# A change to a kernel

A Trainium2 kernel in raw Bass. Each change is traced through the code before it is run; then its result is given, and at the end why.

## The inputs

From the reference program:

~~~python
kernel_name = 'mk_conv_seq_d2_conv_nchw384_r4_236d52'
~~~

The reference program's inputs, by name, type and shape:

~~~text
x: float32 [32, 96, 16, 16]
L0_conv_qkv_w: float32 [96, 288]
L0_conv_qkv_b: float32 [288]
L0_conv_proj_w: float32 [96, 96]
L0_conv_proj_b: float32 [96]
L0_conv_rel_bias: float32 [225, 12]
L0_conv_norm1_g: float32 [96]
L0_conv_norm1_b: float32 [96]
L0_conv_norm2_g: float32 [96]
L0_conv_norm2_b: float32 [96]
L0_conv_fc1_w: float32 [96, 384]
L0_conv_fc1_b: float32 [384]
L0_conv_fc2_w: float32 [384, 96]
L0_conv_fc2_b: float32 [96]
L1_conv_ln_g: float32 [96, 16, 16]
L1_conv_ln_b: float32 [96, 16, 16]
L1_conv_wq_p: float32 [8, 12, 12]
L1_conv_bq_p: float32 [8, 12]
L1_conv_wq_d: float32 [96, 1, 3, 3]
L1_conv_bq_d: float32 [96]
L1_conv_wk_p: float32 [8, 12, 12]
L1_conv_bk_p: float32 [8, 12]
L1_conv_wk_d: float32 [96, 1, 3, 3]
L1_conv_bk_d: float32 [96]
L1_conv_wv_p: float32 [8, 12, 12]
L1_conv_bv_p: float32 [8, 12]
L1_conv_wv_d: float32 [96, 1, 3, 3]
L1_conv_bv_d: float32 [96]
L1_conv_alpha: float32 [8]
L1_conv_w_f: float32 [96, 96]
L1_conv_b_f: float32 [96]
~~~

## The kernel

This version passes the check below. Parts that the changes do not touch are left out, as marked.

~~~python
from contextlib import ExitStack
import numpy as np
import concourse.bass as bass
from concourse import mybir
ALU = mybir.AluOpType
ACT = mybir.ActivationFunctionType
AX_X = mybir.AxisListType.X
F32 = mybir.dt.float32
B, C, H, W = 32, 96, 16, 16
N = H * W
HEADS, HD = 12, 8
WS, SS = 8, 4
WN = WS * WS
GROUP = 4
NG = HEADS // GROUP
PAIRS = 2
HP = HEADS // 2
BANK_HP = 512 // 128
SC = HEADS * WN
VC = HD + 1
HID = 4 * C
# ... lines 22 to 38 stand in the diff
        return
    engine.wait_ge(semaphore, count)
def led_image_loop(engine, step, tail=1, between=None):
    step(-2, -1, 0)
    if between:
        between()
    step(-1, -1, 1)
    image_loop(engine, step, tail)
def image_loop(engine, step, tail=1, lead=1, between=None, start=0):
    for half in range(lead):
        for par in range(2):
            if half * 2 + par >= start:
                step(half * 2 + par, half, par)
        if between:
            between(half)
    with engine.Fori(lead, B // 2 - tail) as i:
        step(i * 2, i, 0)
        step(i * 2 + 1, i, 1)
    for half in range(B // 2 - tail, B // 2):
        step(half * 2, half, 0)
        step(half * 2 + 1, half, 1)
def real(t):
    return not isinstance(t, int) or 0 <= t < B
def up_to(t):
    return min(t + 1, B) if isinstance(t, int) else t + 1
def past(t):
    return isinstance(t, int) and t >= B
def is_image(t, other):
    return isinstance(t, int) and t == other
def build(nc, a):
    ctx = ExitStack()
    with ctx:
        def sb(name, shape, dt=F32):
            return ctx.enter_context(nc.sbuf_tensor(name, shape, dt))
        def sem(name):
            return ctx.enter_context(nc.semaphore(name))
        stream = sb("stream", [C, B * N])
        ident = sb("ident", [128, 128])
        center = sb("center", [C, C])
        average = sb("average", [C, C])
        w = {name: sb(name, shape) for name, shape in (
# ... lines 80 to 93 stand in the diff
            mlp(nc, p2, sem, stream, mixed, stats, center, average, w)
        with ExitStack() as p3:
            channel_attention(nc, p3, sem, stream, mixed, stats, ident, average, w, a["c_stack_ones"], a["out"])
def grid(ap, width=W):
    return ap.rearrange("p (r c) -> p r c", c=width)
def windows(ap):
    return ap.rearrange("p (a w r c) -> p a w r c", a=2, w=2, r=WS)
def weight_loads(a, w):
    def column(name, k=0, n=C):
        return a[name][k * n:(k + 1) * n].rearrange("(c a) -> c a", a=1)
    loads = [
        (w["fc1"][:, :], a["L0_conv_fc1_w"]),
        (w["fc2"][:, :, :], a["L0_conv_fc2_w"].rearrange("(k p) c -> p k c", p=128)),
        (w["fc2_b"][:, :], column("L0_conv_fc2_b")),
        (w["norm2_g"][:, :], column("L0_conv_norm2_g")),
# ... lines 109 to 136 stand in the diff
        return ctx.enter_context(nc.psum_tensor(name, [128, count, 512], F32))
    head_mask = sb("head_mask", [C, GROUP])
    shift_mask = sb("shift_mask", [128, PAIRS, WN])
    rel_rows = sb("rel_rows", [128, WN, HEADS])
    bias = sb("bias", [128, PAIRS, SC])
    w_in = sb("w_in", [C, 3 * C])
# ... lines 143 to 154 left out
    normed = sb("normed", [C, N])
# ... lines 156 to 159 left out
    peak = sb("peak", [128, PAIRS, HEADS])
# ... lines 161 to 173 left out
    ps_v = ps_b[:, 0, 0:PAIRS * C].rearrange("p (w c) -> p w c", c=C)
# ... lines 175 to 177 left out
    normalising_in = sem("normalising_in")
    consts_in = sem("consts_in")
    second_in = sem("second_in")
    rel_in = sem("rel_in")
    set_up = sem("set_up")
    pe_set = sem("pe_set")
    zeroed = sem("zeroed")
    x_landed = [sem("x_landed0"), sem("x_landed1")]
    s = {n: sem(n) for n in (
# ... lines 187 to 195 left out
    def _(sp):
        def column(name):
            return a[name].rearrange("(c a) -> c a", a=1)
        normalising = ((center[:, :], a["c_center"]), (average[:, :], a["c_average"]))
# ... lines 200 to 204 left out
        second = ((shift_mask[:, :, :], a["c_shift_mask"]), (ident[:, :], a["c_ident"]),
                  (w_proj[:, :], a["L0_conv_proj_w"]), (cols[:, 5:6], column("L0_conv_proj_b")))
        assert (len(first), len(second)) == (FIRST, SECOND)
        late = weight_loads(a, w_late)
        def step(t, half, par):
            need(sp, s["rolled"], (t - 1) * 3)
            xt = x[bass.ds(t, 1)] if not isinstance(t, int) else x[t:t + 1]
            xt = xt.rearrange("a c h w -> c (a h w)")
            sp.dma_start(x_in[:, par, 0:N - SS * W], xt[:, SS * W:N]).then_inc(x_landed[par], 16)
# ... lines 214 to 220 stand in the diff
        for dst, src in normalising:
            sp.dma_start(dst, src).then_inc(normalising_in, 16)
        for dst, src in first:
            sp.dma_start(dst, src).then_inc(consts_in, 16)
        step(1, 0, 1)
        for dst, src in second:
            sp.dma_start(dst, src).then_inc(second_in, 16)
        table = a["L0_conv_rel_bias"]
        for upper in range(2):
            for y in range(WS):
                runs = bass.AP(table.tensor, y * REL * HEADS, [[HEADS, WS], [REL * HEADS, WS], [1, WS * HEADS]])
                at = upper * WN + y * WS
                sp.dma_start(rel_rows[at:at + WS, :, :].rearrange("p (r c) h -> p r (c h)", r=WS),
                             runs).then_inc(rel_in, 16)
        image_loop(sp, step, lead=LEAD, between=after_pair, start=2)
# ... lines 236 to 245 stand in the diff
        for e in range(2):
            for par in range(2):
                nc.gpsimd.memset(v_blocks[64 * e:64 * e + 64, par, :, :, :, e, HD:VC], 1.0).then_inc(zeroed, 1)
        def subtract_peak(t, p):
            u = t * 2 + p
            pool.wait_ge(s["peak_ready"], u + 1)
            sc = scores[:, p, :].rearrange("p (h m) -> p h m", m=WN)
            nc.gpsimd.tensor_tensor(sc, sc, peak[:, p, :].unsqueeze(2).to_broadcast((128, HEADS, WN)),
                                    ALU.subtract).then_inc(s["shifted"], 1)
# ... lines 255 to 257 left out
        image_loop(pool, step)
    @block.scalar
    def _(act):
# ... lines 261 to 264 left out
        def inverse_deviation(t):
            act.wait_ge(s["var_ready"], t + 1)
            need(act, s["rstd_ready"], t)
            nc.scalar.activation(log_var[:, :], ps_var, ACT.Ln, bias=eps[:, 0:1]).then_inc(s["log_ready"], 1)
            act.wait_ge(s["log_ready"], t + 1)
            need(act, s["normed_ready"], t)
            nc.scalar.activation(rstd[:, :], log_var[:, :], ACT.Exp, scale=-0.5).then_inc(s["rstd_ready"], 1)
        def copy_q(t):
# ... lines 273 to 276 left out
            nc.scalar.activation(q_sb[:, :], ps_q, ACT.Identity, bias=b_q[:, 0:1], scale=SCALE).then_inc(s["q_copied"], 1)
        def copy_v(t, par):
            act.wait_ge(s["v_ready"], t + 1)
            need(act, s["pv_ready"], (t - 1) * 2)
            for w in range(2):
                for e in range(2):
                    src = ps_v[64 * w:64 * w + 64].rearrange("p a (q e d) -> p a q e d", q=HP, e=2)
                    nc.scalar.copy(v_blocks[64 * e:64 * e + 64, par, :, 0:HP, w, e, 0:HD],
                                   src[:, :, :, e, :]).then_inc(s["v_copied"], 1)
        def exponent(t, p):
            act.wait_ge(s["shifted"], t * 2 + p + 1)
            nc.scalar.activation(scores[:, p, :], scores[:, p, :], ACT.Exp).then_inc(s["probs_ready"], 1)
        def copy_turned(t, p):
            u = t * 2 + p
            for b, cols_b in enumerate((slice(0, 512), slice(512, SC))):
                act.wait_ge(s["turned"], u * 2 + b + 1)
                need(act, s["pv_ready"], u)
                nc.scalar.copy(probs_t[:, cols_b], ps_probs[:, b, 0:cols_b.stop - cols_b.start]).then_inc(s["turned_copied"], 1)
        def copy_ot(t, p, par):
            act.wait_ge(s["ot_ready"], t * 2 + p + 1)
            need(act, s["proj_ready"], t - 1)
            nc.scalar.copy(out_t[:, par, p * 2 * WN:(p + 1) * 2 * WN], ps_ot).then_inc(s["ot_copied"], 1)
        nc.scalar.preload_act_table_set("natural_log_exp_and_others")
        act.wait_ge(zeroed, 6)
# ... lines 301 to 323 left out
    def _(dve):
        def set_up_rest():
            dve.wait_ge(second_in, 16 * SECOND)
            dve.wait_ge(pe_set, 4)
            nc.vector.tensor_tensor(b_proj[:, :], ps_out[0:C, 0, 0:1], cols[:, 5:6], ALU.add).then_inc(set_up, 1)
            dve.wait_ge(rel_in, 16 * 2 * WS)
            for p in range(PAIRS):
                nc.vector.tensor_tensor(bias[:, p, :].rearrange("p (h m) -> p h m", m=WN),
                                        rel_rows[:, ::-1, :].rearrange("p m h -> p h m"),
                                        shift_mask[:, p, :].unsqueeze(1).to_broadcast((128, HEADS, WN)),
                                        ALU.add).then_inc(set_up, 1)
            dve.wait_ge(set_up, 8)
        def roll(t, half, par):
# ... lines 337 to 339 left out
            for w, c0, n, at in ((0, 0, WS, SS), (1, 0, SS, WS + SS), (1, SS, SS, 0)):
                nc.vector.tensor_copy(dst[:, :, w, :, c0:c0 + n],
                                      src[:, :, at:at + n].rearrange("p (a r) c -> p a r c", a=2)).then_inc(s["rolled"], 1)
# ... lines 343 to 410 left out
        led_image_loop(dve, step, tail=2, between=set_up_rest)
        add_residual(B - 1)
    @block.tensor
    def _(pe):
# ... lines 415 to 442 left out
        def make_v(t):
            pe.wait_ge(s["normed_ready"], t + 1)
            need(pe, s["residual_done"], t - 2)
            for p in range(PAIRS):
                mm = nc.tensor.matmul(ps_v[:, p, :], normed[:, p * 2 * WN:(p + 1) * 2 * WN], w_qkv[:, 2 * C:3 * C],
                                      start=True, stop=True, skip_group_check=True)
            mm.then_inc(s["v_ready"], 1)
        def score(t, p):
# ... lines 451 to 454 left out
            for g in range(NG):
                ch = slice(32 * g, 32 * g + 32)
                for w in range(2):
                    tokens = slice((2 * p + w) * WN, (2 * p + w + 1) * WN)
                    q, k = q_sb[ch, tokens], k_blocks[ch, :, tokens]
                    mm = nc.tensor.matmul(ps_scores[64 * w:64 * w + 64, g, 0:GROUP * WN], q, k, start=True, stop=True)
            mm.then_inc(s["scores_ready"], 1)
        def turn(t, p, between=None):
            u = t * 2 + p
            pe.wait_ge(s["probs_ready"], u + 1)
            for b in range(2):
# ... lines 466 to 470 left out
                for q in range(b * BANK_HP, min(HP, (b + 1) * BANK_HP)):
                    mm = nc.tensor.transpose(ps_probs[:, b, (q - b * BANK_HP) * 128:(q - b * BANK_HP + 1) * 128],
                                             scores[:, p, q * 128:(q + 1) * 128], ident[:, :])
                mm.then_inc(s["turned"], 1)
        def weigh(t, p, par):
# ... lines 476 to 478 left out
            for q in range(HP):
                if q % BANK_HP == 0:
                    pe.wait_ge(s["turned_copied"], u * 2 + q // BANK_HP + 1)
                mm = nc.tensor.matmul(ps_out[:, 0, q * 4 * VC:(q + 3) * 4 * VC], probs_t[:, q * 128:(q + 1) * 128],
# ... lines 483 to 525 left out
        led_image_loop(pe, step, between=fold_v)
# ... lines 527 to 534 left out
def mlp(nc, ctx, sem, stream, mixed, stats, center, average, w):
    CHUNKS = B * N // CHUNK
    QUARTERS = 4
    def sb(name, shape, dt=F32):
        return ctx.enter_context(nc.sbuf_tensor(name, shape, dt))
# ... lines 540 to 548 left out
    ps_y = ctx.enter_context(nc.psum_tensor("ps_y", [128, 2, CHUNK], F32))
# ... lines 550 to 562 left out
    def _(pe):
# ... lines 564 to 582 left out
        def up(k, par):
            need(pe, s["gelu_ready"], (k - 1) * HT)
            for h in range(HT):
                nc.tensor.matmul(ps_hidden[:, par * HT + h, :], fc1[:, h * 128:(h + 1) * 128],
                                 mixed[:, bass.ds(k * CHUNK, CHUNK)], start=True, stop=True).then_inc(s["hidden_ready"], 1)
        def down(k, par):
            need(pe, s["sum_ready"], k - 1)
            for h in range(HT):
                pe.wait_ge(s["gelu_ready"], k * HT + h + 1)
                mm = nc.tensor.matmul(ps_y[0:C, par, :], w["fc2"][:, h, :], hidden[:, par, h, :],
                                      start=(h == 0), stop=(h == HT - 1))
            mm.then_inc(s["y_ready"], 1)
# ... lines 595 to 603 left out
    def _(act):
# ... lines 605 to 608 left out
        def normalise_step(k, half, par):
# ... lines 610 to 613 left out
            nc.scalar.activation(log_var[:, par, :], ps_var[0:C, par, :], ACT.Ln, bias=eps[:, 0:1]).then_inc(s["log_ready"], 1)
            act.wait_ge(s["log_ready"], k + 1)
            need(act, s["normed_ready"], k - 1)
            nc.scalar.activation(rstd[:, par, :], log_var[:, par, :], ACT.Exp, scale=-0.5).then_inc(s["rstd_ready"], 1)
# ... lines 618 to 621 left out
        def step(k, half, par):
            need(act, s["y_ready"], k - 1)
            for h in range(HT):
                act.wait_ge(s["hidden_ready"], k * HT + h + 1)
                nc.scalar.activation(hidden[:, par, h, :], ps_hidden[:, par * HT + h, :], ACT.Gelu,
                                     bias=fc1_b[:, h:h + 1]).then_inc(s["gelu_ready"], 1)
# ... lines 628 to 630 left out
    def _(dve):
        nc.vector.tensor_scalar(fc1[:, :], w["fc1"][:, :], w["norm2_g"][:, 0:1], None, ALU.mult).then_inc(set_up, 1)
        dve.wait_ge(pe_set, HT)
        nc.vector.tensor_tensor(fc1_b[:, :], ps_var[:, 1, 0:HT], w["fc1_b"][:, :], ALU.add).then_inc(set_up, 1)
        def copy_centred(k, par):
            dve.wait_ge(s["squares_ready"], k + 1)
            nc.vector.tensor_copy(mixed[:, bass.ds(k * CHUNK, CHUNK)], ps_centred[:, par, :]).then_inc(s["centred_copied"], 1)
        def normalise_step(k, half, par):
# ... lines 639 to 643 left out
            nc.vector.tensor_tensor(chunk, chunk, rstd[:, par, :], ALU.mult).then_inc(s["normed_ready"], 1)
        copy_centred(0, 0)
        chunk_loop(dve, CHUNKS, normalise_step)
        def step(k, half, par):
            dve.wait_ge(s["y_ready"], k + 1)
            need(dve, s["mixed_ready"], (k - 1) * 2 * QUARTERS)
            nc.vector.scalar_tensor_tensor(out=summed[:, par, :], in0=ps_y[0:C, par, :], scalar=w["fc2_b"][:, 0:1],
                                           in1=stream[:, bass.ds(k * CHUNK, CHUNK)],
                                           op0=ALU.add, op1=ALU.add).then_inc(s["sum_ready"], 1)
            dve.wait_ge(s["sum_ready"], k + 1)
            for j in range(2):
                src = windows(summed[:, par, j * N:(j + 1) * N])
                dst = mixed[:, bass.ds(k * CHUNK + j * N, N)].rearrange("p (a r b c) -> p a r b c", a=4, r=SS, b=4)
                blocks, order = (slice(1, 4, 2), slice(0, 3, 2)), (slice(None), slice(None, None, -1))
                for top in range(2):
                    for left in range(2):
                        rows, cs = slice(top * SS, top * SS + SS), slice(left * SS, left * SS + SS)
                        nc.vector.tensor_copy(
                            dst[:, blocks[top], :, blocks[left], :].rearrange("p a r b c -> p a b r c"),
                            src[:, order[top], order[left], rows, cs]).then_inc(s["mixed_ready"], 1)
            for j in range(2):
# ... lines 665 to 709 stand in the diff
    moments_pe = sem("moments_pe")
    log_set = sem("log_set")
    rstd_set = sem("rstd_set")
    products_set = sem("products_set")
# ... lines 714 to 760 stand in the diff
                store(t - 1, 1 - par)
        image_loop(sp, step, tail=3)
        store(B - 1, 1)
        for par in range(2):
# ... lines 765 to 783 stand in the diff
        pads_zeroed(act)
        act.wait_ge(moments_set, 7)
        nc.scalar.activation(log_var[:, :], spread2[:, :, 0], ACT.Ln, scale=0.5, bias=eps[:, 0:1]).then_inc(log_set, 1)
# ... lines 787 to 848 stand in the diff
    def _(dve):
        means, deviations = stats[:, :, 1::3], stats[:, :, 2::3]
        dve.wait_ge(moments_pe, 1)
        nc.vector.tensor_copy(mean2[:, :, :], ps_moments.rearrange("p (t e) -> p t e", e=2)).then_inc(moments_set, 1)
        dve.wait_ge(moments_set, 1)
        nc.vector.tensor_tensor(mean[:, :], mean2[:, :, 0], mean2[:, :, 1], ALU.add).then_inc(moments_set, 1)
        dve.wait_ge(moments_set, 2)
        nc.vector.tensor_scalar(mean[:, :], mean[:, :], 0.5, None, ALU.mult).then_inc(moments_set, 1)
        dve.wait_ge(moments_set, 3)
        nc.vector.tensor_tensor(mean2[:, :, :], means, mean[:, :].unsqueeze(2).to_broadcast((C, B, 2)),
                                ALU.subtract).then_inc(moments_set, 1)
        dve.wait_ge(moments_set, 4)
        nc.vector.tensor_tensor(spread2[:, :, :], mean2[:, :, :], mean2[:, :, :], ALU.mult).then_inc(moments_set, 1)
        dve.wait_ge(moments_set, 5)
        nc.vector.scalar_tensor_tensor(out=spread2[:, :, :], in0=deviations, scalar=2.0 / N, in1=spread2[:, :, :],
                                       op0=ALU.mult, op1=ALU.add).then_inc(moments_set, 1)
# ... lines 865 to 931 stand in the diff
        finish(B - 1, B // 2 - 1, 1)
    @block.tensor
    def _(pe):
# ... lines 935 to 995 stand in the diff
        'L0_conv_fc1_b', 'L0_conv_fc2_w', 'L0_conv_fc2_b', 'L1_conv_ln_g', 'L1_conv_ln_b', 'L1_conv_wq_p',
        'L1_conv_bq_p', 'L1_conv_wq_d', 'L1_conv_bq_d', 'L1_conv_wk_p', 'L1_conv_bk_p', 'L1_conv_wk_d',
        'L1_conv_bk_d', 'L1_conv_wv_p', 'L1_conv_bv_p', 'L1_conv_wv_d', 'L1_conv_bv_d', 'L1_conv_alpha',
        'L1_conv_w_f', 'L1_conv_b_f']
def constants():
    f = np.float32
# ... lines 1002 to 1004 left out
    region = np.repeat([0, 1, 2], [H - WS, WS - SS, SS])
    label = region[:, None] * 3 + region[None, :]
    shift = np.zeros((2, WN, PAIRS, WN), f)
    for p in range(PAIRS):
        for w in range(2):
            win = label[p * WS:(p + 1) * WS, w * WS:(w + 1) * WS].reshape(-1)
            shift[w, :, p, :] = np.where(win[:, None] != win[None, :], -10.0, 0.0)
    head = np.arange(C) // HC
    ones = np.pad(np.ones((H, W), f), 1).reshape(-1)
    stack = np.stack([ones[i * PADW:i * PADW + ROWS] for i in range(SIDE)] + [np.ones(ROWS, f)])
# ... lines 1015 to 1036 left out
~~~

## The check

Each version is built for the chip and then run in the instruction-level simulator with its race detector on. The run must end, and the outputs must be finite and agree with the reference within bounds. A version can fail by a data race, a semaphore race, a deadlock, NaN or inf, wrong values, a read of memory that it has not written, or a refusal by the build. The simulator fills memory that was never written with NaN and refuses most reads of bytes that still belong to an earlier tile.

## Change 1, to the kernel above

~~~diff
--- before.py
+++ after.py
@@ -22,17 +22,20 @@
 HT = HID // 128
 REL = 2 * WS - 1
 NH2, HC = 8, 12
-SET_HEADS = 3
-SET = SET_HEADS * HC
-SETS = -(-NH2 // SET_HEADS)
+HALF_C = C // 2
+TILE_HEADS = 4
+ROUNDS = NH2 // TILE_HEADS
 EPS = 1e-5
 SCALE = HD ** -0.5
 PADW = W + 2
 SIDE = 3
 TAPS = SIDE * SIDE
-STACK = SIDE * SET + SIDE + 1
+STACK = HC * TAPS + TAPS + 1
+PATCH = (H - 1) * PADW + W
+CHUNK = 2 * N
 ROWS = H * PADW
-CHUNK = 2 * N
+SET_HEADS = 3
+SETS = -(-NH2 // SET_HEADS)
 BLOCKED = -1e30
 def need(engine, semaphore, count):
     if isinstance(count, int) and count <= 0:
@@ -80,14 +83,12 @@
             ("fc1", [C, HID]), ("fc2", [128, HT, C]), ("fc1_b", [128, HT]), ("fc2_b", [C, 1]),
             ("norm2_g", [C, 1]), ("norm2_b", [C, 1]),
             ("ln_g", [C, N]), ("ln_b", [C, N]),
-            ("point", [3 * SET, SETS, SET]), ("point_b", [3 * SET, SETS]),
-            ("taps", [3 * SET, SETS, TAPS]), ("taps_b", [3 * SET, SETS]),
-            ("final", [C, C]), ("final_b", [C, 1]), ("alpha", [C, 1]),
-            ("block_mask", [C, C]))}
+            ("point", [C, 3, HC]), ("point_b", [C, 3]), ("taps", [C, 3, TAPS]), ("taps_b", [C, 3]),
+            ("final", [C, 128]), ("final_b", [C, 1]), ("alpha", [C, 1]))}
         weights_in = sem("weights_in")
-        zeroed_points = sem("zeroed_points")
+        zeroed_final = sem("zeroed_final")
         with ExitStack() as p1:
-            window_attention(nc, p1, a, sem, stream, ident, center, average, w, weights_in, zeroed_points)
+            window_attention(nc, p1, a, sem, stream, ident, center, average, w, weights_in, zeroed_final)
         mixed = sb("mixed", [C, B * N])
         stats = sb("stats", [C, B, 6])
         with ExitStack() as p2:
@@ -109,28 +110,21 @@
         (w["norm2_b"][:, :], column("L0_conv_norm2_b")),
         (w["ln_g"][:, :], a["L1_conv_ln_g"].rearrange("c h w -> c (h w)")),
         (w["ln_b"][:, :], a["L1_conv_ln_b"].rearrange("c h w -> c (h w)")),
-        (w["final"][:, :], a["L1_conv_w_f"]),
+        *((w["final"][:, 64 * r:64 * r + HALF_C], a["L1_conv_w_f"][:, r * HALF_C:(r + 1) * HALF_C]) for r in range(2)),
         (w["final_b"][:, :], column("L1_conv_b_f")),
-        (w["block_mask"][:, :], a["c_block_mask"]),
     ]
     loads += [(w["fc1_b"][:, k:k + 1], column("L0_conv_fc1_b", k, 128)) for k in range(HT)]
     for k, n in enumerate("qkv"):
-        for j in range(SET_HEADS):
-            at = slice(j * HC, (j + 1) * HC)
-            heads = a[f"L1_conv_w{n}_p"][j::SET_HEADS]
-            loads.append((w["point"][k * SET + j * HC:k * SET + (j + 1) * HC, 0:heads.shape[0], at],
-                          heads.rearrange("s o c -> o s c")))
-        for name, flat in (("point_b", a[f"L1_conv_b{n}_p"].rearrange("h (c a) -> (h c) a", a=1)),
-                           ("taps", a[f"L1_conv_w{n}_d"].rearrange("c a i j -> c (a i j)")),
-                           ("taps_b", a[f"L1_conv_b{n}_d"].rearrange("(c a) -> c a", a=1))):
-            for g in range(SETS):
-                count = min(SET, C - g * SET)
-                loads.append((w[name][k * SET:k * SET + count, g] if name == "taps" else
-                              w[name][k * SET:k * SET + count, g:g + 1], flat[g * SET:g * SET + count]))
+        loads += [
+            (w["point"][:, k, :], a[f"L1_conv_w{n}_p"].rearrange("h o c -> (h o) c")),
+            (w["point_b"][:, k:k + 1], a[f"L1_conv_b{n}_p"].rearrange("h (c a) -> (h c) a", a=1)),
+            (w["taps"][:, k, :], a[f"L1_conv_w{n}_d"].rearrange("c a i j -> c (a i j)")),
+            (w["taps_b"][:, k:k + 1], a[f"L1_conv_b{n}_d"].rearrange("(c a) -> c a", a=1)),
+        ]
     loads += [(w["alpha"][h * HC:(h + 1) * HC, :],
                a["L1_conv_alpha"][h:h + 1].rearrange("(b a) -> b a", a=1).to_broadcast((HC, 1))) for h in range(NH2)]
     return loads
-def window_attention(nc, ctx, a, sem, stream, ident, center, average, w_late, weights_in, zeroed_points):
+def window_attention(nc, ctx, a, sem, stream, ident, center, average, w_late, weights_in, zeroed_final):
     def sb(name, shape, dt=F32):
         return ctx.enter_context(nc.sbuf_tensor(name, shape, dt))
     def bank(name, count=1):
@@ -214,7 +208,7 @@
             sp.dma_start(x_in[:, par, N - SS * W:N], xt[:, 0:SS * W]).then_inc(x_landed[par], 16)
         def after_pair(half):
             if half == 1:
-                sp.wait_ge(zeroed_points, 4)
+                sp.wait_ge(zeroed_final, 1)
             for dst, src in late[half - 1::LEAD - 1] if half else ():
                 sp.dma_start(dst, src).then_inc(weights_in, 16)
         step(0, 0, 0)
@@ -236,10 +230,7 @@
         sp.wait_ge(weights_in, 16 * len(late))
     @block.gpsimd
     def _(pool):
-        nc.gpsimd.memset(w_late["point"][:, :, :], 0.0).then_inc(zeroed_points, 1)
-        nc.gpsimd.memset(w_late["taps"][:, :, :], 0.0).then_inc(zeroed_points, 1)
-        nc.gpsimd.memset(w_late["point_b"][:, :], 0.0).then_inc(zeroed_points, 1)
-        nc.gpsimd.memset(w_late["taps_b"][:, :], 0.0).then_inc(zeroed_points, 1)
+        nc.gpsimd.memset(w_late["final"][:, :], 0.0).then_inc(zeroed_final, 1)
         nc.gpsimd.memset(v_blocks[:, :, :, :, :, :, :], 0.0).then_inc(zeroed, 1)
         nc.gpsimd.memset(eps[:, :], EPS).then_inc(zeroed, 1)
         pool.wait_ge(zeroed, 2)
@@ -665,45 +656,49 @@
                 dve.wait_ge(s["mixed_ready"], k * 2 * QUARTERS + (j + 1) * QUARTERS)
                 nc.vector.bn_stats(stats[:, bass.ds(k * 2 + j, 1), :], mixed[:, bass.ds(k * CHUNK + j * N, N)]).then_inc(s["stats_ready"], 1)
         chunk_loop(dve, CHUNKS, step)
-def channel_attention(nc, ctx, sem, v_sb, mixed, stats, ident, average, w, stack_ones, out):
+def channel_attention(nc, ctx, sem, stream, mixed, stats, ident, average, w, stack_ones, out):
     def sb(name, shape, dt=F32):
         return ctx.enter_context(nc.sbuf_tensor(name, shape, dt))
-    def bank(name, count=1):
-        return ctx.enter_context(nc.psum_tensor(name, [128, count, 512], F32))
+    def bank(name):
+        return ctx.enter_context(nc.psum_tensor(name, [128, 1, 512], F32))
     moments = sb("moments", [C, B, 2])
     mean2 = sb("mean2", [C, B, 2])
     mean = sb("mean", [C, B])
     spread2 = sb("spread2", [C, B, 2])
     log_var = sb("log_var3", [C, B])
     eps = sb("eps3", [C, 1])
-    products = sb("products", [3 * SET, SETS, SIDE, STACK])
-    conv_w = sb("conv_w", [STACK, SETS, SIDE, 3 * SET])
-    final_w = sb("final_w", [C, C])
+    products = sb("products", [C, 3, STACK])
+    conv_w = sb("conv_w", [STACK, 2, NH2, 32])
+    final_w = sb("final_w", [128, C])
     recip_alpha = sb("recip_alpha", [C, 1])
-    moment = sb("moment", [C, 2])
-    x_scaled = sb("x_scaled", [C, N])
+    own_head = sb("own_head", [128, TILE_HEADS])
+    moment = sb("moment", [C, 2, 2])
     x_gained = sb("x_gained", [C, N])
-    x_pad = sb("x_pad", [SETS * SET, 2, PADW, PADW])
-    x_stack = sb("x_stack", [STACK, 2, SETS, ROWS])
-    qkv = sb("qkv", [3 * SET, 2, SETS, N])
-    tokens = sb("tokens", [128, 2, 2, SETS * SET])
-    logits = sb("logits", [C, C])
-    peak = sb("peak3", [C, 1])
-    neg_peak = sb("neg_peak", [C, 1])
-    row_sum = sb("row_sum", [C, 1])
-    recip_sum = sb("recip_sum", [C, 1])
-    attn = sb("attn", [C, C])
-    av_sb = sb("av_sb", [C, N])
+    x_pad = sb("x_pad", [C, 2, PADW, PADW])
+    x_stack = sb("x_stack", [STACK, 2, NH2, ROWS])
+    qk_sb = sb("qk_sb", [128, ROUNDS, N])
+    v_sb = sb("v_sb", [128, 2, ROUNDS, N])
+    tokens = sb("tokens", [128, 2, ROUNDS, 128])
+    logits = sb("logits", [128, ROUNDS, HC])
+    peak = sb("peak3", [128, ROUNDS])
+    row_sum = sb("row_sum", [128, ROUNDS])
+    recip_sum = sb("recip_sum", [128, ROUNDS])
+    attn = sb("attn", [128, ROUNDS, 64])
+    av_sb = sb("av_sb", [128, N])
     y_sb = sb("y_sb", [C, 2, N])
-    padded_x = nc.dram_tensor("padded_x", (B, SETS * SET, PADW * PADW), F32, kind="Internal").ap()
-    ps_qkv = bank("ps_qkv", SETS)
-    ps_tok_bank = bank("ps_tok")
-    ps_tok = ps_tok_bank[:, 0, 0:2 * SETS * 2 * SET].rearrange("p (n s c) -> p n s c", n=2, s=SETS)
-    ps_gram = bank("ps_gram")[0:C, 0, 0:C]
-    ps_av = bank("ps_av")[0:C, 0, 0:N]
+    padded_x = nc.dram_tensor("padded_x", (B, C, PADW * PADW), F32, kind="Internal").ap()
+    ps_qk_bank = bank("ps_qk")
+    ps_qk = ps_qk_bank[:, 0, :].rearrange("p (r n) -> p r n", r=ROUNDS)
+    ps_v = bank("ps_v3")[:, 0, :].rearrange("p (r n) -> p r n", r=ROUNDS)
+    ps_tok = bank("ps_tok")[:, 0, :].rearrange("p (n r c) -> p n r c", n=2, r=ROUNDS)
+    ps_gram_bank = bank("ps_gram")
+    ps_gram = ps_gram_bank[:, 0, 0:ROUNDS * HC].rearrange("p (r d) -> p r d", r=ROUNDS)
+    ps_av = bank("ps_av")[:, 0, 0:N]
     ps_y_bank = bank("ps_y3")
     ps_y = ps_y_bank[0:C, 0, 0:N]
     ps_moments = ps_y_bank[0:C, 0, 0:2 * B]
+    ps_weights = ps_qk_bank[0:STACK, 0, 0:3 * C].rearrange("p (k c) -> p k c", k=3)
+    ps_final = ps_gram_bank[:, 0, 0:C]
     zeroed = sem("zeroed3")
     ones_in = sem("ones_in")
     moments_set = sem("moments_set")
@@ -714,47 +709,56 @@
     weights_turned = sem("weights_turned")
     weights_copied = sem("weights_copied")
     alpha_set = sem("alpha_set")
+    taps_scaled = sem("taps_scaled")
     written = [sem("written0"), sem("written1")]
-    stacked = [sem("stacked0"), sem("stacked1")]
-    v_moved = [sem("v_moved0"), sem("v_moved1")]
+    stacked_sp = [sem("stacked_sp0"), sem("stacked_sp1")]
+    stacked_pool = [sem("stacked_pool0"), sem("stacked_pool1")]
     out_done = [sem("out_done0"), sem("out_done1")]
     s = {n: sem(n + "_3") for n in (
-        "moment_ready", "scaled", "gained", "normed", "x_padded", "conv_ready", "evacuated", "tok_ready",
-        "tok_copied", "gram_ready", "logits_ready", "peak_ready", "neg_ready", "exp_ready", "recip_ready",
+        "moment_ready", "gained", "normed", "x_padded", "qk_ready", "v_ready", "qk_copied", "v_copied", "tok_ready",
+        "tok_copied", "gram_ready", "peak_ready", "shifted", "exp_ready", "sum_ready", "recip_ready",
         "attn_ready", "av_ready", "av_copied", "final_ready", "y_ready")}
-    SHIFT_LOADS, MOVES = SIDE, SETS
+    ZEROED = 5 + TILE_HEADS
+    ONES = SIDE + 1
+    SP_TAPS, POOL_TAPS = range(0, 4), range(4, TAPS)
     def pads_zeroed(engine):
-        engine.wait_ge(zeroed, 3)
+        engine.wait_ge(zeroed, ZEROED)
+    def patches(t, tap):
+        i, j = divmod(tap, SIDE)
+        image = padded_x[bass.ds(t, 1)]
+        return bass.AP(image.tensor, image.offset + i * PADW + j,
+                       [[PADW * PADW, HC], [HC * PADW * PADW, NH2], [1, PATCH]])
+    def gather(engine, t, half, par, taps, landed):
+        engine.wait_ge(written[par], (half + 1) * 16)
+        need(engine, s["v_ready"], t - 1)
+        for tap in taps:
+            engine.dma_start(x_stack[tap:tap + (HC - 1) * TAPS + 1:TAPS, par, :, 0:PATCH],
+                             patches(t, tap)).then_inc(landed[par], 16)
     block = ctx.enter_context(nc.Block())
     @block.sync
     def _(sp):
-        sp.dma_start(x_stack[SIDE * SET:STACK, :, :, :], stack_ones).then_inc(ones_in, 16)
+        shifted_rows = stack_ones[0:SIDE, 0, 0:1, :]
+        for j in range(SIDE):
+            sp.dma_start(x_stack[HC * TAPS + j:HC * TAPS + j + 2 * SIDE + 1:SIDE, :, :, 0:PATCH].rearrange("p b h m -> p (b h) m"),
+                         shifted_rows[:, :, j:j + PATCH].to_broadcast((SIDE, 2 * NH2, PATCH))).then_inc(ones_in, 16)
+        sp.dma_start(x_stack[STACK - 1:STACK, :, :, :].rearrange("p b h m -> p (b h) m"),
+                     stack_ones[SIDE:SIDE + 1, 0, 0:1, :].to_broadcast((1, 2 * NH2, ROWS))).then_inc(ones_in, 16)
         pads_zeroed(sp)
         def write(t, par):
-            pads_zeroed(sp)
             sp.wait_ge(s["x_padded"], t + 1)
             sp.dma_start(padded_x[bass.ds(t, 1)].rearrange("a p m -> (a p) m"), x_pad[:, par, :, :].rearrange("p r c -> p (r c)")).then_inc(written[par], 16)
-        def stack(t, half, par):
-            pads_zeroed(sp)
-            sp.wait_ge(written[par], (half + 1) * 16)
-            need(sp, s["conv_ready"], (t - 1) * SETS)
-            for i in range(SIDE):
-                sp.dma_start(x_stack[i * SET:(i + 1) * SET, par, :, :],
-                             padded_x[bass.ds(t, 1), :, i * PADW:i * PADW + ROWS].rearrange("a (s c) m -> (a c) s m", c=SET)
-                             ).then_inc(stacked[par], 16)
         def store(t, par):
-            pads_zeroed(sp)
             sp.wait_ge(s["y_ready"], t + 1)
             sp.dma_start(out[bass.ds(t, 1)].rearrange("a c h w -> c (a h w)"), y_sb[:, par, :]).then_inc(out_done[par], 16)
         write(0, 0)
-        stack(0, 0, 0)
+        gather(sp, 0, 0, 0, SP_TAPS, stacked_sp)
         write(1, 1)
-        stack(1, 0, 1)
+        gather(sp, 1, 0, 1, SP_TAPS, stacked_sp)
         write(2, 0)
         write(3, 1)
         def step(t, half, par):
             if not past(t + 2):
-                stack(t + 2, half + 1, par)
+                gather(sp, t + 2, half + 1, par, SP_TAPS, stacked_sp)
             if not past(t + 4):
                 write(t + 4, par)
             if not is_image(t, 0):
@@ -765,19 +769,20 @@
             sp.wait_ge(out_done[par], 16 * (B // 2))
     @block.gpsimd
     def _(pool):
-        nc.gpsimd.memset(products[:, :, :, :], 0.0).then_inc(zeroed, 1)
+        nc.gpsimd.memset(conv_w[:, :, :, :], 0.0).then_inc(zeroed, 1)
         nc.gpsimd.memset(eps[:, :], EPS).then_inc(zeroed, 1)
         nc.gpsimd.memset(x_pad[:, :, :, :], 0.0).then_inc(zeroed, 1)
-        def move_v(t, par):
-            pads_zeroed(pool)
-            pool.wait_ge(s["evacuated"], (t + 1) * SETS)
-            for g in range(SETS):
-                count = min(SET, C - g * SET)
-                pool.dma_start(v_sb[g * SET:g * SET + count, bass.ds(t * N, N)],
-                              qkv[2 * SET:2 * SET + count, par, g, :]).then_inc(v_moved[par], 16)
+        nc.gpsimd.memset(attn[:, :, :], 0.0).then_inc(zeroed, 1)
+        nc.gpsimd.memset(own_head[:, :], 0.0).then_inc(zeroed, 1)
+        pool.wait_ge(zeroed, 5)
+        for k in range(TILE_HEADS):
+            nc.gpsimd.memset(own_head[32 * k:32 * k + 32, k:k + 1], 1.0).then_inc(zeroed, 1)
+        gather(pool, 0, 0, 0, POOL_TAPS, stacked_pool)
+        gather(pool, 1, 0, 1, POOL_TAPS, stacked_pool)
         def step(t, half, par):
-            move_v(t, par)
-        image_loop(pool, step)
+            if not past(t + 2):
+                gather(pool, t + 2, half + 1, par, POOL_TAPS, stacked_pool)
+        image_loop(pool, step, tail=2)
     @block.scalar
     def _(act):
         nc.scalar.preload_act_table_set("natural_log_exp_and_others")
@@ -787,62 +792,58 @@
         act.wait_ge(log_set, 1)
         nc.scalar.activation(moments[:, :, 0], log_var[:, :], ACT.Exp, scale=-0.5).then_inc(rstd_set, 1)
         act.wait_ge(moments_set, 8)
-        def scale(t):
-            pads_zeroed(act)
-            need(act, s["scaled"], t)
-            nc.scalar.copy(moment[:, :], moments[:, bass.ds(t, 1), :].rearrange("p a b -> p (a b)")).then_inc(s["moment_ready"], 1)
-            pads_zeroed(act)
-            act.wait_ge(s["moment_ready"], t + 1)
-            need(act, s["gained"], t)
-            nc.scalar.activation(x_scaled[:, :], mixed[:, bass.ds(t * N, N)], ACT.Identity, bias=moment[:, 1:2],
-                                 scale=moment[:, 0:1]).then_inc(s["scaled"], 1)
-        def pad_x(t, par):
-            pads_zeroed(act)
+        act.wait_ge(rstd_set, 1)
+        def take_moment(t, par):
+            need(act, s["normed"], t - 1)
+            nc.scalar.copy(moment[:, par, :], moments[:, bass.ds(t, 1), :].rearrange("p a b -> p (a b)")).then_inc(s["moment_ready"], 1)
+        def pad_x(t, half, par):
             act.wait_ge(s["normed"], t + 1)
-            nc.scalar.copy(x_pad[0:C, par, 1:H + 1, 1:W + 1], grid(mixed[:, bass.ds(t * N, N)])).then_inc(s["x_padded"], 1)
-        def evacuate(t, half, par, g):
-            act.wait_ge(s["conv_ready"], t * SETS + g + 1)
-            need(act, s["tok_ready"], t - 1)
-            need(act, v_moved[par], half * 16 * MOVES)
-            nc.scalar.copy(qkv[:, par, g, :], ps_qkv[0:3 * SET, g, 0:N]).then_inc(s["evacuated"], 1)
+            need(act, written[par], half * 16)
+            nc.scalar.copy(x_pad[:, par, 1:H + 1, 1:W + 1], grid(mixed[:, bass.ds(t * N, N)])).then_inc(s["x_padded"], 1)
+        def copy_qk(t):
+            act.wait_ge(s["qk_ready"], t + 1)
+            need(act, s["tok_ready"], t)
+            nc.scalar.copy(qk_sb[:, :, :], ps_qk).then_inc(s["qk_copied"], 1)
+        def copy_v(t, par):
+            act.wait_ge(s["v_ready"], t + 1)
+            need(act, s["av_ready"], t - 1)
+            nc.scalar.copy(v_sb[:, par, :, :], ps_v).then_inc(s["v_copied"], 1)
         def exponent(t):
-            act.wait_ge(s["neg_ready"], t + 1)
-            need(act, s["recip_ready"], t)
-            nc.scalar.activation(logits[:, :], logits[:, :], ACT.Exp, bias=neg_peak[:, 0:1],
-                                 accum_out=row_sum[:, 0:1]).then_inc(s["exp_ready"], 1)
+            act.wait_ge(s["shifted"], t + 1)
+            nc.scalar.activation(logits[:, :, :], logits[:, :, :], ACT.Exp).then_inc(s["exp_ready"], 1)
         def copy_av(t):
             act.wait_ge(s["av_ready"], t + 1)
             need(act, s["final_ready"], t)
             nc.scalar.copy(av_sb[:, :], ps_av).then_inc(s["av_copied"], 1)
-        scale(0)
-        pad_x(0, 0)
-        scale(1)
-        pad_x(1, 1)
-        for g in range(SETS):
-            act.wait_ge(weights_turned, SIDE * (g + 1))
-            nc.scalar.copy(conv_w[:, g, :, :], ps_qkv[0:STACK, g, 0:SIDE * 3 * SET].rearrange("p (j m) -> p j m", j=SIDE)).then_inc(weights_copied, 1)
-        act.wait_ge(weights_turned, SIDE * SETS + 1)
-        nc.scalar.copy(final_w[:, :], ps_gram).then_inc(weights_copied, 1)
-        scale(2)
-        pad_x(2, 0)
-        scale(3)
-        pad_x(3, 1)
-        scale(4)
-        for g in range(SETS):
-            evacuate(0, 0, 0, g)
+        take_moment(0, 0)
+        take_moment(1, 1)
+        pad_x(0, 0, 0)
+        pad_x(1, 0, 1)
+        act.wait_ge(weights_turned, 3)
+        for place, kind in enumerate((1, 0, 2)):
+            where = conv_w[:, 0, :, place * HC:(place + 1) * HC] if kind < 2 else conv_w[:, 1, :, 0:HC]
+            nc.scalar.copy(where, ps_weights[:, kind, :].rearrange("p (h c) -> p h c", c=HC)).then_inc(weights_copied, 1)
+        act.wait_ge(weights_turned, 4)
+        nc.scalar.copy(final_w[:, :], ps_final).then_inc(weights_copied, 1)
+        take_moment(2, 0)
+        take_moment(3, 1)
+        pad_x(2, 1, 0)
+        pad_x(3, 1, 1)
+        take_moment(4, 0)
+        copy_qk(0)
+        copy_v(0, 0)
         def step(t, half, par):
             if not is_image(t, 0):
                 copy_av(t - 1)
             if not past(t + 1):
-                evacuate(t + 1, half + par, 1 - par, 0)
+                copy_qk(t + 1)
             exponent(t)
+            if not past(t + 5):
+                take_moment(t + 5, 1 - par)
             if not past(t + 1):
-                evacuate(t + 1, half + par, 1 - par, 1)
-                evacuate(t + 1, half + par, 1 - par, 2)
-            if not past(t + 5):
-                scale(t + 5)
+                copy_v(t + 1, 1 - par)
             if not past(t + 4):
-                pad_x(t + 4, par)
+                pad_x(t + 4, half + 2, par)
         image_loop(act, step, tail=3)
         copy_av(B - 1)
     @block.vector
@@ -865,67 +866,73 @@
         dve.wait_ge(moments_pe, 2)
         nc.vector.tensor_reduce(spread2[:, :, 0], ps_moments.rearrange("p (t e) -> p t e", e=2), AX_X,
                                 ALU.add).then_inc(moments_set, 1)
-        dve.wait_ge(rstd_set, 1)
-        nc.vector.scalar_tensor_tensor(out=moments[:, :, 1], in0=mean[:, :], scalar=-1.0, in1=moments[:, :, 0],
-                                       op0=ALU.mult, op1=ALU.mult).then_inc(moments_set, 1)
-        def affine(t, half, par):
-            dve.wait_ge(s["scaled"], t + 1)
-            need(dve, s["normed"], t)
-            nc.vector.tensor_tensor(x_gained[:, :], x_scaled[:, :], w["ln_g"][:, :], ALU.mult).then_inc(s["gained"], 1)
+        nc.vector.tensor_scalar(moments[:, :, 1], mean[:, :], -1.0, None, ALU.mult).then_inc(moments_set, 1)
+        def take_gain(t, par):
+            dve.wait_ge(s["moment_ready"], t + 1)
+            nc.vector.scalar_tensor_tensor(out=x_gained[:, :], in0=mixed[:, bass.ds(t * N, N)], scalar=moment[:, par, 1:2],
+                                           in1=w["ln_g"][:, :], op0=ALU.add, op1=ALU.mult).then_inc(s["gained"], 1)
+        def take_offset(t, par):
             dve.wait_ge(s["gained"], t + 1)
-            need(dve, written[par], half * 16)
-            nc.vector.tensor_tensor(mixed[:, bass.ds(t * N, N)], x_gained[:, :], w["ln_b"][:, :],
-                                    ALU.add).then_inc(s["normed"], 1)
+            nc.vector.scalar_tensor_tensor(out=mixed[:, bass.ds(t * N, N)], in0=x_gained[:, :], scalar=moment[:, par, 0:1],
+                                           in1=w["ln_b"][:, :], op0=ALU.mult, op1=ALU.add).then_inc(s["normed"], 1)
         def copy_tokens(t):
             dve.wait_ge(s["tok_ready"], t + 1)
             need(dve, s["gram_ready"], t)
-            for n in range(2):
-                nc.vector.tensor_copy(tokens[:, n, :, :].rearrange("p k (s c) -> p s k c", s=SETS),
-                                      ps_tok[:, n, :, :].rearrange("p s (k c) -> p s k c", k=2)).then_inc(s["tok_copied"], 1)
-        def make_logits(t):
+            nc.vector.tensor_copy(tokens[:, :, :, :], ps_tok).then_inc(s["tok_copied"], 1)
+        def shift_logits(t):
             dve.wait_ge(s["gram_ready"], t + 1)
-            need(dve, s["attn_ready"], t)
-            nc.vector.scalar_tensor_tensor(out=logits[:, :], in0=ps_gram, scalar=recip_alpha[:, 0:1],
-                                           in1=w["block_mask"][:, :], op0=ALU.mult, op1=ALU.add).then_inc(s["logits_ready"], 1)
-            dve.wait_ge(s["logits_ready"], t + 1)
-            need(dve, s["neg_ready"], t)
-            nc.vector.tensor_reduce(peak[:, :], logits[:, :], AX_X, ALU.max).then_inc(s["peak_ready"], 1)
+            need(dve, s["attn_ready"], t * ROUNDS)
+            nc.vector.tensor_reduce(peak[:, :], ps_gram, AX_X, ALU.max).then_inc(s["peak_ready"], 1)
             dve.wait_ge(s["peak_ready"], t + 1)
-            need(dve, s["exp_ready"], t)
-            nc.vector.tensor_scalar(neg_peak[:, :], peak[:, :], -1.0, None, ALU.mult).then_inc(s["neg_ready"], 1)
+            nc.vector.tensor_tensor(logits[:, :, :], ps_gram, peak[:, :].unsqueeze(2).to_broadcast((128, ROUNDS, HC)),
+                                    ALU.subtract).then_inc(s["shifted"], 1)
         def normalise(t):
             dve.wait_ge(s["exp_ready"], t + 1)
+            nc.vector.tensor_reduce(row_sum[:, :], logits[:, :, :], AX_X, ALU.add).then_inc(s["sum_ready"], 1)
+            dve.wait_ge(s["sum_ready"], t + 1)
             nc.vector.reciprocal(recip_sum[:, :], row_sum[:, :]).then_inc(s["recip_ready"], 1)
             dve.wait_ge(s["recip_ready"], t + 1)
             need(dve, s["av_ready"], t)
-            nc.vector.tensor_scalar(attn[:, :], logits[:, :], recip_sum[:, 0:1], None, ALU.mult).then_inc(s["attn_ready"], 1)
+            for r in range(ROUNDS):
+                nc.vector.scalar_tensor_tensor(
+                    out=attn[:, r, 0:HALF_C].rearrange("p (h d) -> p h d", d=HC),
+                    in0=logits[:, r, :].unsqueeze(1).to_broadcast((128, TILE_HEADS, HC)), scalar=recip_sum[:, r:r + 1],
+                    in1=own_head[:, :].unsqueeze(2).to_broadcast((128, TILE_HEADS, HC)),
+                    op0=ALU.mult, op1=ALU.mult).then_inc(s["attn_ready"], 1)
         def finish(t, half, par):
             dve.wait_ge(s["final_ready"], t + 1)
             need(dve, out_done[par], half * 16)
             nc.vector.scalar_tensor_tensor(out=y_sb[:, par, :], in0=ps_y, scalar=w["final_b"][:, 0:1],
                                            in1=mixed[:, bass.ds(t * N, N)], op0=ALU.add, op1=ALU.add).then_inc(s["y_ready"], 1)
-        affine(0, 0, 0)
-        dve.wait_ge(zeroed, 3)
-        for g in range(SETS):
-            taps = w["taps"][:, g, :].rearrange("p (i j) -> p j i", i=SIDE)
-            nc.vector.tensor_tensor(products[:, g, :, 0:SIDE * SET].rearrange("p j (i c) -> p j i c", i=SIDE),
-                                    w["point"][:, g, :].unsqueeze(1).unsqueeze(1).to_broadcast((3 * SET, SIDE, SIDE, SET)),
-                                    taps.unsqueeze(3).to_broadcast((3 * SET, SIDE, SIDE, SET)),
+        take_gain(0, 0)
+        take_offset(0, 0)
+        nc.vector.reciprocal(recip_alpha[:, :], w["alpha"][:, :]).then_inc(alpha_set, 1)
+        dve.wait_ge(alpha_set, 1)
+        nc.vector.tensor_scalar(w["taps"][:, 1, :], w["taps"][:, 1, :], recip_alpha[:, 0:1], None, ALU.mult).then_inc(taps_scaled, 1)
+        nc.vector.tensor_scalar(w["taps_b"][:, 1:2], w["taps_b"][:, 1:2], recip_alpha[:, 0:1], None, ALU.mult).then_inc(taps_scaled, 1)
+        dve.wait_ge(taps_scaled, 2)
+        for k in range(3):
+            nc.vector.tensor_tensor(products[:, k, 0:HC * TAPS].rearrange("p (c t) -> p c t", t=TAPS),
+                                    w["point"][:, k, :].unsqueeze(2).to_broadcast((C, HC, TAPS)),
+                                    w["taps"][:, k, :].unsqueeze(1).to_broadcast((C, HC, TAPS)),
                                     ALU.mult).then_inc(products_set, 1)
-            nc.vector.tensor_scalar(products[:, g, :, SIDE * SET:SIDE * SET + SIDE], taps, w["point_b"][:, g:g + 1], None,
+            nc.vector.tensor_scalar(products[:, k, HC * TAPS:STACK - 1], w["taps"][:, k, :], w["point_b"][:, k:k + 1], None,
                                     ALU.mult).then_inc(products_set, 1)
-            nc.vector.tensor_copy(products[:, g, 0, STACK - 1:STACK], w["taps_b"][:, g:g + 1]).then_inc(products_set, 1)
-        affine(1, 0, 1)
-        nc.vector.reciprocal(recip_alpha[:, :], w["alpha"][:, :]).then_inc(alpha_set, 1)
-        affine(2, 1, 0)
-        affine(3, 1, 1)
-        dve.wait_ge(alpha_set, 1)
+            nc.vector.tensor_copy(products[:, k, STACK - 1:STACK], w["taps_b"][:, k:k + 1]).then_inc(products_set, 1)
+        take_gain(1, 1)
+        take_offset(1, 1)
+        for t in (2, 3):
+            take_gain(t, t % 2)
+            take_offset(t, t % 2)
+        dve.wait_ge(zeroed, ZEROED)
         def step(t, half, par):
             copy_tokens(t)
-            make_logits(t)
+            if not past(t + 4):
+                take_gain(t + 4, par)
+            shift_logits(t)
+            if not past(t + 4):
+                take_offset(t + 4, par)
             normalise(t)
-            if not past(t + 4):
-                affine(t + 4, half + 2, par)
             if not is_image(t, 0):
                 finish(t - 1, half if par else half - 1, 1 - par)
         image_loop(dve, step, tail=3)
@@ -935,61 +942,70 @@
         nc.tensor.matmul(ps_moments, average[:, :], stats[:, :, 1::3], start=True, stop=True).then_inc(moments_pe, 1)
         pe.wait_ge(moments_set, 6)
         nc.tensor.matmul(ps_moments, average[:, :], spread2[:, :, :], start=True, stop=True).then_inc(moments_pe, 1)
-        for g in range(SETS):
-            pe.wait_ge(products_set, 3 * (g + 1))
-            for j in range(SIDE):
-                nc.tensor.transpose(ps_qkv[0:STACK, g, j * 3 * SET:(j + 1) * 3 * SET], products[:, g, j, :],
-                                    ident[0:3 * SET, 0:3 * SET]).then_inc(weights_turned, 1)
-        nc.tensor.transpose(ps_gram, w["final"][:, :], ident[0:C, 0:C]).then_inc(weights_turned, 1)
-        pe.wait_ge(weights_copied, SETS + 1)
-        pe.wait_ge(ones_in, 16)
-        def convolve(t, half, par, g):
-            pe.wait_ge(stacked[par], (half + 1) * 16 * SHIFT_LOADS)
-            need(pe, s["evacuated"], (t - 1) * SETS + g + 1)
-            for j in range(SIDE):
-                mm = nc.tensor.matmul(ps_qkv[0:3 * SET, g, 0:N], conv_w[:, g, j, :],
-                                      grid(x_stack[:, par, g, :], PADW)[:, :, j:j + W],
-                                      start=(j == 0), stop=(j == SIDE - 1))
-            mm.then_inc(s["conv_ready"], 1)
-        def turn_tokens(t, par):
-            need(pe, s["tok_copied"], t * 2)
-            for g in range(SETS):
-                pe.wait_ge(s["evacuated"], t * SETS + g + 1)
-                for n in range(2):
-                    mm = nc.tensor.transpose(ps_tok[:, n, g, :], qkv[0:2 * SET, par, g, n * 128:(n + 1) * 128],
-                                             ident[0:2 * SET, 0:2 * SET])
+        for k in range(3):
+            pe.wait_ge(products_set, 3 * (k + 1))
+            nc.tensor.transpose(ps_weights[:, k, :], products[:, k, :], ident[0:C, 0:C]).then_inc(weights_turned, 1)
+        nc.tensor.transpose(ps_final, w["final"][:, :], ident[0:C, 0:C]).then_inc(weights_turned, 1)
+        pe.wait_ge(weights_copied, 4)
+        pe.wait_ge(ones_in, 16 * ONES)
+        pads_zeroed(pe)
+        def convolve(t, par, kind, ps, ready):
+            for r in range(ROUNDS):
+                for k in range(TILE_HEADS):
+                    h = r * TILE_HEADS + k
+                    mm = nc.tensor.matmul(ps[32 * k:32 * k + 32, r, :], conv_w[:, kind, h, :],
+                                          grid(x_stack[:, par, h, :], PADW)[:, :, 0:W], start=True, stop=True)
+            mm.then_inc(ready, 1)
+        def convolve_qk(t, half, par):
+            pe.wait_ge(stacked_sp[par], (half + 1) * 16 * len(SP_TAPS))
+            pe.wait_ge(stacked_pool[par], (half + 1) * 16 * len(POOL_TAPS))
+            need(pe, s["qk_copied"], t)
+            convolve(t, par, 0, ps_qk, s["qk_ready"])
+        def convolve_v(t, par):
+            need(pe, s["v_copied"], t)
+            convolve(t, par, 1, ps_v, s["v_ready"])
+        def turn_tokens(t):
+            pe.wait_ge(s["qk_copied"], t + 1)
+            need(pe, s["tok_copied"], t)
+            for n in range(2):
+                for r in range(ROUNDS):
+                    mm = nc.tensor.transpose(ps_tok[:, n, r, :], qk_sb[:, r, n * 128:(n + 1) * 128], ident[:, :])
             mm.then_inc(s["tok_ready"], 1)
         def gram(t):
-            pe.wait_ge(s["tok_copied"], (t + 1) * 2)
-            need(pe, s["logits_ready"], t)
-            for n in range(2):
-                mm = nc.tensor.matmul(ps_gram, tokens[:, n, 1, 0:C], tokens[:, n, 0, 0:C], start=(n == 0), stop=(n == 1))
+            pe.wait_ge(s["tok_copied"], t + 1)
+            need(pe, s["shifted"], t)
+            for r in range(ROUNDS):
+                for n in range(2):
+                    for k in range(TILE_HEADS):
+                        mm = nc.tensor.matmul(ps_gram[32 * k:32 * k + 32, r, :], tokens[:, n, r, 32 * k:32 * k + 32],
+                                              tokens[:, n, r, 32 * k + HC:32 * k + 2 * HC], start=(n == 0), stop=(n == 1))
             mm.then_inc(s["gram_ready"], 1)
-        def attend(t, half, par):
-            pe.wait_ge(s["attn_ready"], t + 1)
-            pe.wait_ge(v_moved[par], (half + 1) * 16 * MOVES)
+        def attend(t, par):
+            pe.wait_ge(s["attn_ready"], (t + 1) * ROUNDS)
+            pe.wait_ge(s["v_copied"], t + 1)
             need(pe, s["av_copied"], t)
-            nc.tensor.matmul(ps_av, attn[:, :], v_sb[:, bass.ds(t * N, N)], start=True, stop=True).then_inc(s["av_ready"], 1)
+            for r in range(ROUNDS):
+                mm = nc.tensor.matmul(ps_av[64 * r:64 * r + 64, :], attn[:, r, :], v_sb[:, par, r, :], start=True, stop=True)
+            mm.then_inc(s["av_ready"], 1)
         def finalise(t):
             pe.wait_ge(s["av_copied"], t + 1)
             need(pe, s["y_ready"], t)
             nc.tensor.matmul(ps_y, final_w[:, :], av_sb[:, :], start=True, stop=True).then_inc(s["final_ready"], 1)
-        for g in range(SETS):
-            convolve(0, 0, 0, g)
+        convolve_qk(0, 0, 0)
+        convolve_v(0, 0)
         def step(t, half, par):
-            turn_tokens(t, par)
+            turn_tokens(t)
             if not is_image(t, 0):
-                attend(t - 1, half if par else half - 1, 1 - par)
+                attend(t - 1, 1 - par)
             if not past(t + 1):
-                convolve(t + 1, half + par, 1 - par, 0)
+                convolve_qk(t + 1, half + par, 1 - par)
             gram(t)
             if not past(t + 1):
-                convolve(t + 1, half + par, 1 - par, 1)
-                convolve(t + 1, half + par, 1 - par, 2)
+                convolve_v(t + 1, 1 - par)
             if not is_image(t, 0):
                 finalise(t - 1)
         image_loop(pe, step, tail=3)
-        attend(B - 1, B // 2 - 1, 1)
+        attend(B - 1, 1)
         finalise(B - 1)
 _INS = ['x', 'L0_conv_qkv_w', 'L0_conv_qkv_b', 'L0_conv_proj_w', 'L0_conv_proj_b', 'L0_conv_rel_bias',
         'L0_conv_norm1_g', 'L0_conv_norm1_b', 'L0_conv_norm2_g', 'L0_conv_norm2_b', 'L0_conv_fc1_w',
~~~

### Trace

1. The diff, hunk by hunk.
 - Constants: HALF_C=48, TILE_HEADS=4, ROUNDS=2, STACK=12*9+9+1=118, PATCH=15*18+16=286, ROWS=288. `SET` goes, SETS stays 3.
 - Weights: `point`, `taps` and biases become 96-partition tiles with a kind index. `final` is [96,128]. The block mask goes.
 - Loads: `final` in two 48-column halves, the rest one load per kind.
 - Phase 1: `zeroed_final` (1) replaces `zeroed_points` (4), one memset of `final`.
 - Channel attention: new buffers, six banks (qk, v, tok, gram, av, y), `ZEROED`=9, gathers split over SP (taps 0-3) and Pool (taps 4-8).
 - ACT, DVE, PE: heads at 32-partition pitch, new normalisation, new softmax.

2. Weight tiles: is any part read unwritten? `point[:, k, :]` receives (8*12) rows by 12, `taps[:, k, :]` 96 by 9, and the biases 96 by 1, so all three are fully loaded. `final` columns 48-63 and 112-127 come only from `memset(w_late["final"])`. SP waits `zeroed_final` 1 before its late loads at half 1, so the memset precedes them.

3. Space. The large tiles are `stream` and `mixed` at 32 KiB each and `x_stack` at 2*8*288*4=18432 bytes. The other new tiles are a few KiB each, far from the limit. PSUM falls from seven banks to six. `ps_qk`, `ps_v` and `ps_tok` are each 512 fp32, exactly one bank.

4. Patch geometry. Row `c*9+tap` gets channel h*12+c of `padded_x` at offset i*18+j. The last element is 38+285=323, inside 324. `convolve` reads to 15*18+15=285, so columns 286 and 287 are never read. The bias rows are 108+j, 111+j and 114+j, from `shifted_rows[:, :, j:j+PATCH]`, which ends at 288 for j=2. Row 117 is ones. `products` writes 108+9+1=118 columns in the same (c t) order.

5. Does the algebra hold? `conv_w` slot 0 has k at columns 0-11, q at 12-23 and zeros above; slot 1 has v at 0-11. `recip_alpha` scales the taps and depthwise bias of k alone, hence the whole k result. Gram rows 0-11 of a quadrant are k against q, as in the removed product. Rows 12-23 are q against q and rows 24-31 are zero. Their softmax is finite after peak subtraction and meets zero rows of `v_sb`. `own_head` keeps head k's rows in output columns 12k..12k+11. `attn` columns 48-63 stay zero from the memset, matching the zero gaps in `final_w`.

6. Written bits. `convolve` writes r=0 then r=1 in each quadrant, both with start and stop; a later start clears bits and leaves data. In `gram` each quadrant sees r=0,n=0 start; r=0,n=1 stop; then r=1. The interleaved open groups lie in different 32-partition quadrants, and the Trainium skill's "PSUM — Partial Sum Buffer" page says those are independent. Outputs start at 0/32/64/96 with M=32, or 0/64 with M=64.

7. Normalisation: `moments[:, :, 1]` is now -mean, and `x_gained=(x-mean)*g` is then scaled by rstd and offset by b, which is equivalent. The `rstd_set` wait is gone on DVE: ACT writes index 0 while DVE writes index 1. The bytes are disjoint. ACT waits `moments_set` 8 and `rstd_set` 1 before reading pairs.

8. `moment` slots: `take_moment(t)` needs normed t-1, so image t-2 has finished with that slot. At t=4 it needs 3, so image 2 is done.

9. `x_gained` has one buffer, and the old `need(dve, s["normed"], t)` before its write is removed. Can `take_gain(t)` overwrite it under `take_offset(t-1)`? For t=2, ACT issued `take_moment(2)` after `pad_x(1, 0, 1)`, which waited normed 2; ordered. For t=3, `take_moment(3)` precedes `pad_x(2, 1, 0)` and needs only normed 2, so no semaphore puts `take_offset(2)` before `take_gain(3)`. Both are adjacent DVE instructions. This is write after read. The Vector queue is strict FIFO, and the "VectorE: DVE Perf Modes" page of the Trainium skill reports stale data for read after write on one engine, with nothing for this direction. Neither instruction has a two-port mode, so each streams ascending and the earlier read leads the later write. In the loop, `take_gain(t+4)` follows the waits of `normalise(t-1)`. Whether the detector counts the t=3 pair stays an open risk.

10. The read after write on `x_gained` is held by `dve.wait_ge(s["gained"], t + 1)`. `take_offset` writes `mixed` in place after the same wait.

11. Padding and DRAM. `pad_x(t)` needs `written[par]` at half*16; for image 6, half 3, that is 48, covering images 0, 2, 4. SP issues write(2) only after gather(0) waited 16, and write(t+4) only after gather(t+2) waited its count, so each `written` semaphore has one DMA in flight. Pool's wait at 16 cannot be met by a later image.

12. Stack slots. `gather(t)` needs `v_ready` t-1, meaning image t-2's v convolution is complete; qk was earlier on PE. PE waits 64 and 80 per half, and the next image's increments start only after those waits passed. Ones DMAs touch rows 108-117 only; PE waits 64 for them.

13. PSUM and SBUF reuse. `convolve_qk(t+1)` needs qk_copied t+1; `convolve_v(t+1)` needs v_copied t+1. Transposes need tok_copied t, and gram needs shifted t, after both DVE reads. `copy_v(t)` needs av_ready t-1 for its slot. `attn` writes need av_ready t, and `attend` waits 2(t+1). `ps_weights` and `ps_final` are drained by weights_copied 4. Zeroed: 5+4=9 increments against a wait of 9.

14. Deadlock hunt, step 0: PE turns 0 and convolves qk 1. DVE copies tokens, then `take_gain(4)` waits moment_ready 5, set before the ACT loop. Gram 0, shift, exponent, `take_offset(4)`, normalise follow. ACT `pad_x(4)` waits normed 5 and written 32; write(2) is already issued. Step 12: `take_moment(17)` needs normed 16, from DVE step 11. PE step 12 needs gather(13), in SP step 11, which needs v_ready 12 from PE step 10. Tail: ACT at t=26 takes moment 31 and skips at 27; Pool and SP gather 30 and 31 at t=28, 29; `attend(31)`, `finalise(31)` and `copy_av(31)` match `finish(31)`. No cycle appears.

15. Legality. Each Vector instruction has at most one PSUM input, with 4-byte writes. Pool touches no PSUM. DMA destinations step partitions in dim 0 alone (step 9 or 3).

16. Weighing. No certain fault turned up. The riskiest access is `take_gain(3)` writing `x_gained` behind `take_offset(2)`, held only by the Vector queue's order. If the detector demands a semaphore there, it is a data race. A pass is the likelier outcome, with moderate confidence.

Verdict before the run: it passes the check (chance of passing: 62 in 100).

### Result

The version failed with a data race.

~~~text
RaceCondition: Single-core race (core 0)
WRITE(x_gained) without proper synchronization with prior op READ(x_gained) which is DVE instruction #820, but this WRITE is only synchronized with DVE instructions through #819.
Prior Instruction I-2783 : DVE TensorScalarPtr wait:S[gained_3]>=3 out=[dt.float32@mixed_set+512:[[8192, 96], [1, 256]]] in=[dt.float32@x_gained_set:[[256, 96], [1, 256]], dt.float32@moment_set:[[4, 96], [1, 1]], dt.float32@ln_b_set:[[256, 96], [1, 256]]] op0=AluOpType.mult reverse0=False op1=AluOpType.add reverse1=False apply_transpose=False is_tensor_scalar_addr=False is_scalar_tensor_tensor=True is_tensor_tensor_scan=False negate_second_output=False  update:S[normed_3]++1
Current Instruction I-2785 : DVE TensorScalarPtr wait:S[moment_ready_3]>=4 out=[dt.float32@x_gained_set:[[256, 96], [1, 256]]] in=[dt.float32@mixed_set+768:[[8192, 96], [1, 256]], dt.float32@moment_set+3:[[4, 96], [1, 1]], dt.float32@ln_g_set:[[256, 96], [1, 256]]] op0=AluOpType.add reverse0=False op1=AluOpType.mult reverse1=False apply_transpose=False is_tensor_scalar_addr=False is_scalar_tensor_tensor=True is_tensor_tensor_scan=False negate_second_output=False  update:S[gained_3]++1
~~~

## Trying a fix

Step 9 found it. The WRITE, instruction I-2785 waiting `moment_ready_3` >= 4, is `take_gain(3)`; the READ, DVE #820, is `take_offset(2)`, recognisable by `gained_3` >= 3. A repair can make the write wait for `normed` 3, the count the removed line supplied for every image.

~~~diff
--- before.py
+++ after.py
@@ -870,4 +870,5 @@
         def take_gain(t, par):
             dve.wait_ge(s["moment_ready"], t + 1)
+            need(dve, s["normed"], t)
             nc.vector.scalar_tensor_tensor(out=x_gained[:, :], in0=mixed[:, bass.ds(t * N, N)], scalar=moment[:, par, 1:2],
                                            in1=w["ln_g"][:, :], op0=ALU.add, op1=ALU.mult).then_inc(s["gained"], 1)
~~~

Before `take_gain(t)` writes `x_gained`, `normed` at t now proves that `take_offset(t - 1)` has finished reading it. That increment comes from an earlier DVE instruction in the lead and in every loop step, so the wait adds no cycle, and it needs no space. Other single buffers, `peak`, `row_sum`, `recip_sum` and `logits`, already have such a wait. The remaining risk is a second fault in the loop, which the early stop hid; a pass is likelier. Chance of passing: 85 in 100.

The patched version passed the check.

The run confirms the patch: `need(dve, s["normed"], t)` cures the fault by ordering the write behind the reader's completion, though the patched version was not run on a chip. No second fault showed. It adds an order only at t=3; for the other images, earlier waits already cover the reader. Raising the count in `take_moment` to t would be another place.

## Why change 1 failed

The deciding rule comes from the checker's message: it wants the earlier read known complete even for a write after a read between two Vector instructions. Before the change `affine` held `need(dve, s["normed"], t)` for these lines. For a chip the matter is open. The Vector queue is strict FIFO, and the measured stale reads after writes settle nothing for this direction.

The trace in hindsight. Step 9 found the exact pair, let "the earlier read leads the later write" stand in for a wait and left the pair as "an open risk"; step 16 still called a pass the likelier outcome. What went unchecked was whether queue order counts as synchronisation.

The printed code pointed the other way: the removed `need(dve, s["normed"], t)` guarded this same DVE pair. `make_logits` likewise held `need(dve, s["neg_ready"], t)` before rewriting `peak`, which DVE itself reads.

Step 9's "Neither instruction has a two-port mode" is sound, since both take two tensor inputs and a two-port mode needs a single source, but it does not supply a wait.

Its other counts hold. `take_gain(1)`, which step 9 does not check, follows the DVE waits on `alpha_set` and `taps_scaled`, whose increments come from instructions after `take_offset(0)`. `take_gain(2)` is covered by `normed` 2 through `pad_x(1, 0, 1)`, and `take_gain(4)` by `normed` 4 through `pad_x(3, 1, 1)`. Later loop trips are covered by the `sum_ready` and `recip_ready` waits inside `normalise`. In the patched version the explicit wait covers all of them directly.

To carry over. When a rewrite drops a wait in front of a write to a single-buffered tile, count which completed increment covers the last reader on each trip, in the prologue and in the loop. If none does and no explicit drain or barrier stands between, this checker reports a race even when reader and writer are neighbours on the Vector queue.
